# A change to a kernel

A Trainium2 kernel in raw Bass. Each change is traced through the code before it is run; then its result is given, and at the end why.

## The inputs

From the reference program:

~~~python
kernel_name = 'mk_adaln_ffn_d1_seqx_r4_7fd389'
~~~

The reference program's inputs, by name, type and shape:

~~~text
x: float32 [16, 256, 512]
cond_2048: float32 [16, 512]
L0_cond_Wq: float32 [256, 256]
L0_cond_Wk: float32 [256, 256]
L0_cond_Wv: float32 [256, 256]
L0_cond_b: float32 [1]
L0_ffn_w_gate_up: float32 [4096, 512]
L0_ffn_w_proj: float32 [512, 2048]
~~~

## The kernel

This version passes the check below. Parts that the changes do not touch are left out, as marked.

~~~python
from contextlib import ExitStack
import concourse.bass as bass
from concourse import mybir
F32 = mybir.dt.float32
F32R = mybir.dt.float32r
BF16 = mybir.dt.bfloat16
ALU = mybir.AluOpType
ACT = mybir.ActivationFunctionType
AX = mybir.AxisListType
P = 128
NB, C, T = 16, 256, 512
NH, DH = 16, 16
GH = 4
NG = NH // GH
CT, TT = C // P, T // P
UNITS = 2 * TT
FF, D = 2048, 512
FT, KT = FF // P, D // P
QUANT = 64
NEG_INF = -1e30
SCALE = 1.0 / DH ** 0.5
RMS_EPS = 1.1920928955078125e-07
MIN_SCALE = 1.0011717677116394e-08
ROUND_UP = 257.0 / 512.0
Q_PART = (0, 0, 0, 1, 1, 2)
K_PART = (0, 1, 2, 0, 1, 0)
NPROD = len(Q_PART)
ROW_BIAS = NPROD * DH
ROW_MAX = ROW_BIAS + 3
ROWS = ROW_MAX + 3
SHIFT = 2.0 ** 20
CHUNKS = 3
WG = T // QUANT
def wait(eng, sem, value, passed=None):
    if isinstance(value, int) and value <= 0:
        return
    eng.wait_ge(sem, value)
    if passed is not None and not isinstance(value, int):
        eng.sem_inc(passed, 1)
def attention(nc, x, mask, wq, wk, wv, b, w_gate_up, w_proj, parts_d, bias_d, y_d, wgu_d, wp_d):
    with ExitStack() as ctx:
        def sb(name, shape, dt=F32):
            return ctx.enter_context(nc.sbuf_tensor(name, shape, dt))
        def sem(name):
            return ctx.enter_context(nc.semaphore(name))
# ... lines 46 to 61 left out
        vx = sb("vx", [P, 2, TT, NH, 2 * DH])
# ... lines 63 to 66 left out
        probs = sb("probs", [P, TT, GH, T])
# ... lines 68 to 80 left out
        sc_ps = [ctx.enter_context(nc.psum_tensor(f"sc_ps{i}", [P, 2, T], F32)) for i in range(2)]
        mx_ps = [ctx.enter_context(nc.psum_tensor(f"mx_ps{i}", [P, T], F32)) for i in range(2)]
        av_ps = ctx.enter_context(nc.psum_tensor("av_ps", [P, T], F32))
        misc = ctx.enter_context(nc.psum_tensor("misc", [P, T], F32))
# ... lines 85 to 89 left out
        shift_in = sem("shift_in")
# ... lines 91 to 102 left out
        qkx_in = [sem("qkx_in0"), sem("qkx_in1")]
# ... lines 104 to 114 left out
        av_done = sem("av_done")
# ... lines 116 to 121 left out
        sp_passed = sem("sp_passed")
        pool_passed = sem("pool_passed")
# ... lines 124 to 132 left out
        def tasks(first, last):
            out = []
            for st in range(NG):
                if not (first and st == 0):
                    out.append((st, 2, "max", st - 1))
                if not last:
                    if st == 0:
                        out += [(st, 0, "qk", 0), (st, 4, "qk", 1), (st, 6, "qk", 2)]
                    if st == 1:
                        out += [(st, 0, "qk", 3)]
                    if st == 3:
                        out += [(st, 4, "v", 0), (st, 6, "v", 1)]
                if not first:
                    if st == 2:
                        out += [(st, 4, "y", 0), (st, 5, "y", 1), (st, 7, "y", 2)]
                    if st == 3:
                        out += [(st, 0, "y", 3)]
            return sorted(out, key=lambda t: (t[0], t[1]))
        def bodies(eng, body):
            body(0, 0, 0, True, False)
            with eng.Fori(0, (NB - 2) // 2) as n:
                body(2 * n + 1, n, 1, False, False)
                body(2 * n + 2, n + 1, 0, False, False)
            body(NB - 1, NB // 2 - 1, 1, False, True)
# ... lines 157 to 165 left out
            def load_x(batch, par):
                sp.dma_start(xs[:, par, :, :], x[batch].rearrange("(k p) t -> p k t", p=P)).then_inc(x_in[par], 16)
                sp.dma_start(mask_b[:, par, :], mask[bass.ds(batch, 1), :].broadcast_to([P, T])).then_inc(mask_in[par], 16)
            def load_w(batch):
                for c in range(2):
                    sp.dma_start(wf[:, c, :], w_gate_up.rearrange("(n c p) d -> n c p d", c=2, p=P)[batch, c]).then_inc(wf_in, 16)
                sp.dma_start(wf[:, 2, :], w_proj.rearrange("(n r) (q d) -> n (r q) d", n=NB, d=T)[batch]).then_inc(wf_in, 16)
# ... lines 173 to 178 left out
            def store_parts(batch, par, i):
                tile = 4 * batch + i
                wait(sp, qk_split, tile + 1, sp_passed)
                sp.dma_start(parts_d[par, i // 2, :, P * (i % 2):P * (i % 2) + P, :].rearrange("s c t -> c s t"),
                             parts[:, i % 2, :, :]).then_inc(parts_out[i % 2], 16)
# ... lines 184 to 192 left out
            def load_max(group, par, g):
                wait(sp, max_split, group + 1, sp_passed)
                for i in range(3):
                    sp.dma_start(qx[ROW_MAX + i:ROW_MAX + i + 1, par, GH * g:GH * g + GH, :],
                                 max_p[:, i, :]).then_inc(max_in, 16)
# ... lines 198 to 204 left out
            def body(batch, uses, par, first, last):
                group = 4 * batch
                if not first:
                    load_max(group - 1, 1 - par, NG - 1)
                if not isinstance(batch, int) or batch + 2 < NB:
                    wait(sp, v_ready, 2 * batch + 2, sp_passed)
                    load_x(batch + 2, par)
                if not last:
                    for i in (0, 1, 2):
                        store_parts(batch + 1, 1 - par, i)
                load_max(group, par, 0)
                if not last:
                    store_parts(batch + 1, 1 - par, 3)
                load_max(group + 1, par, 1)
                if not last:
                    wait(sp, scored, UNITS * group, sp_passed)
                    load_qkx(batch + 1, 1 - par)
                load_max(group + 2, par, 2)
                if not first:
                    wait(sp, y_done, 4 * batch, sp_passed)
                    sp.dma_start(y_d[batch - 1].rearrange("(k p) c -> p k c", p=P), y_s[:, :, :]).then_inc(y_out, 16)
                wait(sp, w_quant, CHUNKS * batch + CHUNKS, sp_passed)
                for c in range(2):
                    sp.dma_start(wgu_d.rearrange("(n c p) d -> n c p d", c=2, p=P)[batch, c], wq2[:, c, :]).then_inc(w_out, 16)
                sp.dma_start(wp_d.rearrange("(n r) (q d) -> n (r q) d", n=NB, d=T)[batch], wq2[:, 2, :]).then_inc(w_out, 16)
                if not last:
                    load_w(batch + 1)
# ... lines 232 to 272 left out
            def weights(batch, c):
                n = CHUNKS * batch + c
                wait(pool, w_big, n + 1, pool_passed)
                if c == 0:
                    wait(pool, w_out, 16 * CHUNKS * batch, pool_passed)
                v3 = [t[:, c, :].rearrange("p (g q) -> p g q", q=QUANT) for t in (wq1, wq2)]
                scale = wscale[:, c, :].unsqueeze(2).broadcast_to([P, WG, QUANT])
                pool.tensor_tensor(wq1[:, c, :], wbig[:, c, :], wsign[:, c, :], ALU.mult).then_inc(w_step, 1)
                wait(pool, w_step, 3 * n + 1)
                pool.tensor_tensor(v3[1], v3[0], scale, ALU.mult).then_inc(w_step, 1)
                wait(pool, w_step, 3 * n + 2)
                pool.tensor_tensor(wq1[:, c, :], wq2[:, c, :], wb[:, c, :], ALU.subtract).then_inc(w_step, 1)
                wait(pool, w_step, 3 * n + 3)
                pool.tensor_tensor(wq2[:, c, :], wb[:, c, :], wq1[:, c, :], ALU.add).then_inc(w_quant, 1)
# ... lines 287 to 289 left out
            def body(batch, uses, par, first, last):
                group = 4 * batch
                if not last:
                    split_qk(batch + 1, 0)
                if not first:
                    split_max(group - 1)
                if not last:
                    split_qk(batch + 1, 1)
                    split_qk(batch + 1, 2)
                    split_qk(batch + 1, 3)
                split_max(group)
                weights(batch, 0)
                split_max(group + 1)
                weights(batch, 1)
                split_max(group + 2)
                weights(batch, 2)
# ... lines 306 to 308 left out
        def _(act):
# ... lines 310 to 313 left out
            def copy_q(batch, i):
                wait(act, qk_ready, 4 * batch + i + 1)
                wait(act, qk_split, 4 * batch + i - 1)
                act.activation(qk_f[:, i % 2, :], misc[:, :], ACT.Copy).then_inc(qk_copied, 1)
            def lead(batch, i):
                tile = 4 * batch + i
                wait(act, qk_copied, tile + 1)
                wait(act, parts_out[i % 2], 32 * batch + 16 * (i // 2))
                act.activation(parts[:, i % 2, 0, :], qk_f[:, i % 2, :], ACT.Copy).then_inc(lead_done, 1)
            def copy_v(batch, par, i):
                wait(act, v_ready, 2 * batch + i + 1)
                for k in range(2):
                    act.activation(vx[:, par, 2 * i + k, :, 0:DH],
                                   misc[:, C * k:C * k + C].rearrange("p (h d) -> p h d", d=DH), ACT.Copy).then_inc(v_copied, 1)
            for i in range(4):
                if i < 2:
# ... lines 330 to 334 left out
            def copy_max(group):
                wait(act, max_turned, group + 1)
                wait(act, max_split, group)
                act.activation(max_f[:, :], misc[0:GH * TT, 0:P], ACT.Copy, scale=1.0 / SHIFT).then_inc(max_copied, 1)
            def exps(group, j):
                unit = UNITS * group + j
                k, half = j // 2, j % 2
                wait(act, scored, unit + 1)
                if half == 0:
                    wait(act, av_done, TT * (group - 1) + k + 1)
                act.activation(probs[:, k, 2 * half:2 * half + 2, :], sc_ps[j % 2][:, :, :], ACT.Exp).then_inc(exp_done, 1)
            def copy_av(group, g):
                wait(act, av_done, TT * group + TT)
                wait(act, y_turned, TT * (group - g) // NG if isinstance(group, int) else group - g)
                act.activation(av_s[:, g, :], av_ps[:, :], ACT.Copy).then_inc(av_copied, 1)
            def weights(batch, c):
                n = CHUNKS * batch + c
                wait(act, wf_in, 16 * CHUNKS * batch + 16 * CHUNKS)
                wait(act, w_quant, n - CHUNKS + 1)
                act.activation(wb[:, c, :], wf[:, c, :], ACT.Copy).then_inc(w_cast, 1)
                yield
                act.activation(wsign[:, c, :], wf[:, c, :], ACT.Sign).then_inc(w_cast, 1)
                yield
                act.activation(wmag[:, c, :], wf[:, c, :], ACT.Abs).then_inc(w_cast, 1)
            def step(batch, par, st, do_tasks, exp_group, av_group):
                chunk = weights(batch, st - 1) if st > 0 and do_tasks else iter(())
                for j in range(UNITS):
                    if exp_group is not None:
                        exps(exp_group, j)
                    if j in (1, 3, 5):
                        next(chunk, None)
                    if j == 2 and av_group is not None:
                        copy_av(av_group, (st + 1) % NG)
                    for (s, at, kind, i) in do_tasks:
                        if (s, at) != (st, j):
                            continue
                        if kind == "max":
                            copy_max(4 * batch + i)
                        elif kind == "qk":
                            if i < 2:
                                copy_q(batch + 1, i)
                            lead(batch + 1, i)
                        elif kind == "v":
                            copy_v(batch + 1, 1 - par, i)
            def body(batch, uses, par, first, last):
                for st in range(NG):
                    s = 4 * batch + st
                    step(batch, par, st, tasks(first, last),
                         None if first and st < 2 else s - 2, None if first and st < 3 else s - 3)
# ... lines 384 to 389 left out
        def _(dve):
            dve.memset(shift_row[:, :], SHIFT).then_inc(fills, 1)
            dve.memset(zero[:, :], 0.0).then_inc(fills, 1)
            dve.memset(vx[:, :, :, :, DH:2 * DH], 0.0).then_inc(v_fill, 1)
            dve.wait_ge(v_fill, 1)
            dve.memset(vx[:, :, :, :, DH:DH + 1], 1.0).then_inc(v_fill, 1)
# ... lines 396 to 412 left out
            def copy_k(batch, half, par, i):
                wait(dve, qk_ready, 4 * batch + i + 1)
                wait(dve, qk_split, 4 * batch + i - 1)
                wait(dve, mask_in[par], 16 * half + 16)
                dve.scalar_tensor_tensor(out=qk_f[:, i % 2, :], in0=misc[:, :], scalar=SCALE, in1=mask_b[:, par, :],
                                         op0=ALU.mult, op1=ALU.mult).then_inc(qk_copied, 1)
            copy_k(0, 0, 0, 2)
            copy_k(0, 0, 0, 3)
            def max_bank(s, par, i):
                n = GH * TT * s + i
                wait(dve, max_scored, n + 1)
                if i == 0:
                    wait(dve, max_turned, s - 1)
                dve.tensor_reduce(out=neg_max[:, par, i:i + 1], in_=mx_ps[i % 2][:, :], axis=AX.X, op=ALU.max,
                                  negate=True).then_inc(max_done, 1)
# ... lines 428 to 437 left out
            def weights(batch, c):
                n = CHUNKS * batch + c
                wait(dve, w_cast, 3 * n + 3)
                groups = wmag[:, c, :].rearrange("p (g q) -> p g q", q=QUANT)
                dve.tensor_reduce(out=wabs[:, c, :], in_=groups, axis=AX.X, op=ALU.add).then_inc(w_sum, 1)
                yield
                dve.wait_ge(w_sum, n + 1)
                dve.tensor_scalar(wscale[:, c, :], wabs[:, c, :], 1.0 / QUANT, MIN_SCALE, ALU.mult, ALU.max).then_inc(w_scale, 1)
                dve.wait_ge(w_scale, n + 1)
                dve.tensor_scalar(wlimit[:, c, :], wscale[:, c, :], ROUND_UP, None, ALU.mult).then_inc(w_limit, 1)
                yield
                dve.wait_ge(w_limit, n + 1)
                dve.tensor_tensor(wbig[:, c, :].rearrange("p (g q) -> p g q", q=QUANT), groups,
                                  wlimit[:, c, :].unsqueeze(2).broadcast_to([P, WG, QUANT]), ALU.is_gt).then_inc(w_big, 1)
            def body(batch, uses, par, first, last):
                chunk = iter(())
                for st in range(NG):
                    s = 4 * batch + st
                    for j in range(UNITS):
                        if j == 0:
                            for _ in chunk:
                                pass
                        if j == 6 and st > 0:
                            chunk = weights(batch, st - 1)
                            next(chunk)
                        if j == 7:
                            next(chunk, None)
                        max_bank(s, st % 2, 2 * j)
                        max_bank(s, st % 2, 2 * j + 1)
                        for (ts, at, kind, i) in tasks(first, last):
                            if (ts, at) != (st, j):
                                continue
                            if kind == "qk" and i >= 2:
                                copy_k(batch + 1, uses + par, 1 - par, i)
                            elif kind == "y":
                                y_tile(batch - 1, i)
                for _ in chunk:
                    pass
# ... lines 476 to 479 left out
        def _(pe):
            pe.wait_ge(ident_step, 2)
            pe.wait_ge(weights_in, 48)
            for i in range(3):
# ... lines 484 to 489 left out
                last.then_inc(wt_ready, 1)
            def project_qk(batch, half, par, i):
                wait(pe, x_in[par], 16 * half + 16)
                for k in range(CT):
                    last = pe.matmul(misc[:, :], w_t[:, i // 2, k, P * (i % 2):P * (i % 2) + P], xs[:, par, k, :],
                                     start=(k == 0), stop=(k == CT - 1))
                last.then_inc(qk_ready, 1)
            def project_v(batch, par, i):
                for a in range(2):
                    t0 = P * (2 * i + a)
                    for k in range(CT):
                        last = pe.matmul(misc[:, C * a:C * a + C], xs[:, par, k, t0:t0 + P], w_t[:, 2, k, :],
                                         start=(k == 0), stop=(k == CT - 1))
                last.then_inc(v_ready, 1)
            def turn_max(group, par):
                wait(pe, max_done, GH * TT * group + GH * TT)
                pe.transpose(misc[0:GH * TT, 0:P], neg_max[:, par, :], ident[:, :]).then_inc(max_turned, 1)
            def turn_y(i):
                for g in range(NG):
                    last = pe.transpose(misc[:, P * g:P * g + P], av_s[:, g, P * i:P * i + P], ident[:, :])
                last.then_inc(y_turned, 1)
            def after(kind, batch, i):
                if kind == "w":
                    pe.wait_ge(misc_free, i + 1)
                elif kind == "qk":
                    wait(pe, qk_copied, 4 * batch + i + 1)
                elif kind == "v":
                    wait(pe, v_copied, 4 * batch + 2 * i + 2)
                elif kind == "max":
                    wait(pe, max_copied, 4 * batch + i + 1)
                elif kind == "y":
                    wait(pe, y_done, TT * batch + i + 1)
            after("w", 0, 2)
            for i in range(4):
# ... lines 524 to 529 left out
            project_v(0, 0, 1)
            def step(batch, half, par, st, do_tasks, previous, exp, av, with_max, first=False):
                s = 4 * batch + st
                for j in range(UNITS):
                    k, hh = j // 2, j % 2
                    if exp:
                        group, g = s - 2, (st + 2) % NG
                        gpar = par if st >= 2 else 1 - par
                        unit = UNITS * group + j
                        if j == 0:
                            wait(pe, max_in, 48 * group + 48)
                        wait(pe, exp_done, unit - 1)
                        for h in range(2):
                            head = GH * g + 2 * hh + h
                            last = pe.matmul(sc_ps[j % 2][:, h, :], kx[0:ROWS, gpar, head, P * k:P * k + P],
                                             qx[0:ROWS, gpar, head, :], start=True, stop=True)
                        last.then_inc(scored, 1)
                    if with_max:
                        if st == 0 and j == 0:
                            if first:
                                pe.wait_ge(shift_in, 64)
                            wait(pe, qkx_in[par], 16 * (2 * NPROD + 1) * (half + 1))
                        max_bank(s, par, st, j // 2 * 4 + j % 2)
                    if j % 2 == 1:
                        ak = (j - 1) // 2 - 1
                        if (ak < 0 and av) or (ak >= 0 and exp):
                            lag = 3 if ak < 0 else 2
                            ak = TT - 1 if ak < 0 else ak
                            values(s - lag, (st - lag) % NG, par if st >= lag else 1 - par, ak,
                                   batch if st >= lag else batch - 1)
                        if with_max:
                            max_bank(s, par, st, j // 2 * 4 + 2)
                    for (ts, at, kind, i) in do_tasks:
                        if (ts, at) != (st, j):
                            continue
                        after(*previous)
                        if kind == "max":
                            turn_max(4 * batch + i, (st - 1) % 2)
                            previous = ("max", batch, i)
                        elif kind == "qk":
                            project_qk(batch + 1, half + par, 1 - par, i)
                            previous = ("qk", batch + 1, i)
                        elif kind == "v":
                            project_v(batch + 1, 1 - par, i)
                            previous = ("v", batch + 1, i)
                        elif kind == "y":
                            if i == 0:
                                wait(pe, av_copied, 4 * batch)
                            turn_y(i)
                            previous = ("y", batch - 1, i)
                    if j % 2 == 1 and with_max:
                        max_bank(s, par, st, j // 2 * 4 + 3)
                return previous
            def max_bank(s, par, st, i):
                h, q = i // TT, i % TT
                wait(pe, max_done, GH * TT * s + i - 1)
                pe.matmul(mx_ps[i % 2][:, :], qx[0:ROW_MAX, par, GH * st + h, P * q:P * q + P],
                          kx[0:ROW_MAX, par, GH * st + h, :], start=True, stop=True).then_inc(max_scored, 1)
            def values(group, g, par, k, batch):
                wait(pe, exp_done, UNITS * group + 2 * k + 2)
                if k == 0:
                    wait(pe, av_copied, group)
                    wait(pe, v_copied, 4 * batch + 4)
                for h in range(GH):
                    last = pe.matmul(av_ps[32 * h:32 * h + 32, :], vx[:, par, k, GH * g + h, :], probs[:, k, h, :],
                                     start=(k == 0), stop=(k == TT - 1), tile_position=(0, 32 * h))
                last.then_inc(av_done, 1)
            def body(batch, uses, par, first, last):
                order = tasks(first, last)
                previous = ("v", batch, 1) if not first else ("v", 0, 1)
                for st in range(NG):
                    previous = step(batch, uses, par, st, order, previous,
                                    not (first and st < 2), not (first and st < 3), True, first)
            bodies(pe, body)
            wait(pe, max_copied, 4 * NB - 1)
            turn_max(4 * NB - 1, 1)
            for st in range(2):
                step(NB, NB // 2, 0, st, [], None, True, True, False)
            values(4 * NB - 1, NG - 1, 1, TT - 1, NB - 1)
            wait(pe, max_copied, 4 * NB)
            wait(pe, av_copied, 4 * NB)
            for i in range(TT):
# ... lines 612 to 614 left out
def feed_forward(nc, x, y_d, wgu_d, wp_d, out):
    PAIRS = NB // 2
    N = 2 * C
    with ExitStack() as ctx:
        def sb(name, shape, dt=F32):
            return ctx.enter_context(nc.sbuf_tensor(name, shape, dt))
        def sem(name):
            return ctx.enter_context(nc.semaphore(name))
        wgu = sb("wgu", [P, KT, 2 * FF], F32R)
        wp = sb("wp", [P, FT, D], F32R)
        with ExitStack() as inner:
            ident_b = inner.enter_context(nc.sbuf_tensor("ident_b", [P, P], BF16))
            gu_n = inner.enter_context(nc.sbuf_tensor("gu_n", [P, 2 * FT, D], BF16))
            p_n = inner.enter_context(nc.sbuf_tensor("p_n", [P, KT, FF], BF16))
            banks = [inner.enter_context(nc.psum_tensor(f"wt_ps{i}", [P, KT, P], BF16)) for i in range(4)]
            idb = inner.enter_context(nc.semaphore("idb"))
            w_in = [inner.enter_context(nc.semaphore(f"w_in{i}")) for i in range(5)]
            turned = inner.enter_context(nc.semaphore("turned"))
            copied = [inner.enter_context(nc.semaphore(f"wcopied{i}")) for i in range(2)]
            block = inner.enter_context(nc.Block())
            TILES = 3 * FT
            Q = 2 * FT // 4
            @block.sync
            def _(sp):
                src = wgu_d.rearrange("(r p) d -> p r d", p=P)
                for i in range(4):
                    sp.dma_start(gu_n[:, Q * i:Q * i + Q, :], src[:, Q * i:Q * i + Q, :]).then_inc(w_in[i], 16)
                sp.dma_start(p_n[:, :, :], wp_d.rearrange("(r p) f -> p r f", p=P)).then_inc(w_in[4], 16)
            @block.gpsimd
            def _(pool):
                pool.memset(ident_b[:, :], 0.0).then_inc(idb, 1)
                pool.wait_ge(idb, 1)
                pool.affine_select(out=ident_b[:, :], in_=ident_b[:, :], compare_op=ALU.not_equal, fill=1.0, base=0,
                                   pattern=[[-1, P]], channel_multiplier=1).then_inc(idb, 1)
            @block.tensor
            def _(pe):
                pe.wait_ge(idb, 2)
                for t in range(TILES):
                    if t < 2 * FT and t % Q == 0:
                        pe.wait_ge(w_in[t // Q], 16)
                    if t == 2 * FT:
                        pe.wait_ge(w_in[4], 16)
                    if t >= 4:
                        pe.wait_ge(copied[t % 2], (t - 4) // 2 + 1)
                    for k in range(KT):
                        src = gu_n[:, t, P * k:P * k + P] if t < 2 * FT else p_n[:, k, P * (t - 2 * FT):P * (t - 2 * FT) + P]
                        last = pe.transpose(banks[t % 4][:, k, :], src, ident_b[:, :])
                    last.then_inc(turned, 1)
            def target(t):
                if t < 2 * FT:
                    return wgu[:, :, P * t:P * t + P]
                return wp[:, t - 2 * FT, :].rearrange("p (k d) -> p k d", k=KT)
            @block.scalar
            def _(act):
                for t in range(0, TILES, 2):
                    act.wait_ge(turned, t + 1)
                    act.activation(target(t), banks[t % 4][:, :, :], ACT.Copy).then_inc(copied[0], 1)
            @block.vector
            def _(dve):
                for t in range(1, TILES, 2):
                    dve.wait_ge(turned, t + 1)
                    dve.tensor_copy(target(t), banks[t % 4][:, :, :]).then_inc(copied[1], 1)
        yf = sb("yf", [P, KT, N])
        yh = sb("yh", [P, 2, KT, N], F32R)
        yl = sb("yl", [P, 2, KT, N], F32R)
        silu = sb("silu", [P, 2, N])
        h = sb("h", [P, 2, N])
        hh = sb("hh", [P, 2, N], F32R)
# ... lines 683 to 691 left out
        gate_ps = [ctx.enter_context(nc.psum_tensor(f"gate_ps{i}", [P, N], F32)) for i in range(2)]
        up_ps = [ctx.enter_context(nc.psum_tensor(f"up_ps{i}", [P, N], F32)) for i in range(2)]
        out_ps = [ctx.enter_context(nc.psum_tensor(f"out_ps{i}", [P, D], F32)) for i in range(4)]
        y_in = sem("y_in")
        y_lead = sem("y_lead")
        y_split = sem("y_split")
        x_in = sem("xt_in")
        gate_ready = sem("gate_ready")
        up_ready = sem("up_ready")
# ... lines 701 to 714 left out
        sp_passed = sem("sp_passed")
        pool_passed = sem("pool_passed")
        block = ctx.enter_context(nc.Block())
        @block.sync
        def _(sp):
            def load_y(n):
                for a in range(2):
                    sp.dma_start(yf[:, :, C * a:C * a + C],
                                 y_d.rearrange("(n a) (k p) c -> n a p k c", a=2, p=P)[n, a]).then_inc(y_in, 16)
            def load_x(n):
                sp.dma_start(xt[:, :, :], x.rearrange("(n a) (k p) d -> n p (a k) d", a=2, p=P)[n]).then_inc(x_in, 16)
            def store(n):
                wait(sp, res_done, 4 * n + 8, sp_passed)
                sp.dma_start(out.rearrange("(n a) (k p) d -> n p (a k) d", a=2, p=P)[n], res[:, :, :]).then_inc(res_out, 16)
            load_y(0)
            load_x(0)
            sp.wait_ge(y_split, 1)
            load_y(1)
            with sp.Fori(0, PAIRS - 2) as n:
                store(n)
                load_x(n + 1)
                wait(sp, y_split, n + 2, sp_passed)
                load_y(n + 2)
            store(PAIRS - 2)
            load_x(PAIRS - 1)
            store(PAIRS - 1)
            sp.wait_ge(res_out, 16 * PAIRS)
        @block.gpsimd
        def _(pool):
            pool.memset(ones[:, :], 1.0).then_inc(ones_done, 1)
            pool.memset(power[:, :], -0.5).then_inc(ones_done, 1)
            pool.wait_ge(ones_done, 2)
            def split_y(n, par):
                wait(pool, y_in, 32 * n + 32, pool_passed)
                wait(pool, up_ready, FT * (n - 1), pool_passed)
                pool.tensor_copy(yh[:, par, :, :], yf[:, :, :]).then_inc(y_lead, 1)
                wait(pool, y_lead, n + 1)
                pool.tensor_tensor(yl[:, par, :, :], yf[:, :, :], yh[:, par, :, :], ALU.subtract).then_inc(y_split, 1)
            def add_squares(n, par):
                for f in range(FT):
                    wait(pool, sq_done, FT * n + f + 1, pool_passed)
                    if f == 0:
                        wait(pool, ssq_summed, n - 1, pool_passed)
                        pool.tensor_copy(ssq[:, par, :], sq[:, f % 2, :]).then_inc(ssq_done, 1)
                    else:
                        wait(pool, ssq_done, FT * n + f)
                        pool.tensor_tensor(ssq[:, par, :], ssq[:, par, :], sq[:, f % 2, :], ALU.add).then_inc(ssq_done, 1)
                    if f in (1, 5):
                        yield
            def inverse(n):
                wait(pool, inv_step, n + 1, pool_passed)
                wait(pool, res_done, 4 * n + 4)
                pool.tensor_tensor(inv[:, 1, :], inv[:, 0, :], power[:, :], ALU.pow).then_inc(inv_done, 1)
            def body(n, par, first=False, last=False):
                between = add_squares(n, par)
                next(between)
                if not first:
                    inverse(n - 1)
                next(between)
                if not last:
                    split_y(n + 1, 1 - par)
                for _ in between:
                    pass
            split_y(0, 0)
            body(0, 0, first=True)
            with pool.Fori(0, (PAIRS - 2) // 2) as n:
                body(2 * n + 1, 1)
                body(2 * n + 2, 0)
            body(PAIRS - 1, 1, last=True)
            inverse(PAIRS - 1)
        @block.scalar
        def _(act):
            def copy_raw(n):
                for i in (0, 1, 2, 3):
                    wait(act, proj_used, FT * n + FT)
                    wait(act, res_done, 4 * n + i + 1)
                    act.activation(raw[:, i, :], out_ps[i][:, :], ACT.Copy).then_inc(raw_done, 1)
            def tile(n, f):
                t = FT * n + f
                wait(act, gate_ready, t + 1)
                wait(act, h_done, t - 1)
                act.activation(silu[:, f % 2, :], gate_ps[f % 2][:, :], ACT.Silu).then_inc(silu_done, 1)
            def lead(n, f):
                t = FT * n + f
                wait(act, h_done, t + 1)
                wait(act, proj_used, t - 1)
                act.activation(hh[:, f % 2, :], h[:, f % 2, :], ACT.Copy).then_inc(hh_done, 1)
                wait(act, ssq_done, t - 1)
                act.activation(sq[:, f % 2, :], h[:, f % 2, :], ACT.Square).then_inc(sq_done, 1)
            def body(n, par, first=False):
                for f in range(FT):
                    tile(n, f)
                    if f == 1 and not first:
                        pass
                    lead(n, f)
                    if f == 0 and not first:
                        copy_raw(n - 1)
            body(0, 0, True)
            with act.Fori(0, (PAIRS - 2) // 2) as n:
                body(2 * n + 1, 1)
                body(2 * n + 2, 0)
            body(PAIRS - 1, 1)
            copy_raw(PAIRS - 1)
        @block.vector
        def _(dve):
            def tile(n, f):
                t = FT * n + f
                wait(dve, silu_done, t + 1)
                wait(dve, up_ready, t + 1)
                wait(dve, sq_done, t - 1)
                wait(dve, hl_done, t - 1)
                dve.tensor_tensor(h[:, f % 2, :], up_ps[f % 2][:, :], silu[:, f % 2, :], ALU.mult).then_inc(h_done, 1)
                wait(dve, hh_done, t + 1)
                dve.tensor_tensor(hl[:, f % 2, :], h[:, f % 2, :], hh[:, f % 2, :], ALU.subtract).then_inc(hl_done, 1)
            def inverse(n, par):
                wait(dve, ssq_summed, n + 1)
                wait(dve, inv_done, n)
                dve.tensor_scalar(inv[:, 0, :], out_ps[0][:, 0:4], 1.0 / FF, RMS_EPS, ALU.mult, ALU.add).then_inc(inv_step, 1)
            def finish(n, i):
                if i == 0:
                    wait(dve, inv_done, n + 1)
                    wait(dve, x_in, 16 * n + 16)
                    wait(dve, res_out, 16 * n)
                wait(dve, raw_done, 4 * n + i + 1)
                dve.scalar_tensor_tensor(out=res[:, i, :], in0=raw[:, i, :], scalar=inv[:, 1, i:i + 1], in1=xt[:, i, :],
                                         op0=ALU.mult, op1=ALU.add).then_inc(res_done, 1)
            def body(n, par, first=False):
                for f in range(FT):
                    tile(n, f)
                    if not first:
                        if f == 1:
                            inverse(n - 1, 1 - par)
                        if 2 <= f < 6:
                            finish(n - 1, f - 2)
            dve.memset(res[:, 0, 0:1], 0.0).then_inc(res_done, 4)
            body(0, 0, True)
            with dve.Fori(0, (PAIRS - 2) // 2) as n:
                body(2 * n + 1, 1)
                body(2 * n + 2, 0)
            body(PAIRS - 1, 1)
            inverse(PAIRS - 1, 1)
            for i in range(4):
                finish(PAIRS - 1, i)
        @block.tensor
        def _(pe):
            pe.wait_ge(ones_done, 2)
            def sum_squares(n, par):
                wait(pe, ssq_done, FT * n + FT)
                wait(pe, raw_done, 4 * n + 4)
                for i in range(4):
                    last = pe.matmul(out_ps[0][:, i:i + 1], ssq[:, par, P * i:P * i + P], ones[:, :], start=True, stop=True)
                last.then_inc(ssq_summed, 1)
            def project(n, f):
                t = FT * n + f
                wait(pe, hl_done, t + 1)
                for i in (1, 2, 3, 0):
                    if f == 0 and i == 1:
                        wait(pe, raw_done, 4 * n)
                    if f == 0 and i == 0:
                        wait(pe, inv_step, n)
                    for part in (hh, hl):
                        last = pe.matmul(out_ps[i][:, :], part[:, f % 2, P * i:P * i + P], wp[:, f, :],
                                         start=(f == 0 and part is hh), stop=(f == FT - 1 and part is hl))
                last.then_inc(proj_used, 1)
            def body(n, par, first=False):
                wait(pe, y_split, n + 1)
                for f in range(FT):
                    t = FT * n + f
                    wait(pe, h_done, t - 1)
                    for col, bank, ready in ((0, gate_ps, gate_ready), (FF, up_ps, up_ready)):
                        for k in range(KT):
                            for part in (yh, yl):
                                last = pe.matmul(bank[f % 2][:, :], wgu[:, k, col + P * f:col + P * f + P], part[:, par, k, :],
                                                 start=(k == 0 and part is yh), stop=(k == KT - 1 and part is yl))
                        last.then_inc(ready, 1)
                    if f == 0:
                        if not first:
                            project(n - 1, FT - 1)
                    else:
                        if f == 1 and not first:
                            sum_squares(n - 1, 1 - par)
                        project(n, f - 1)
            body(0, 0, True)
            with pe.Fori(0, (PAIRS - 2) // 2) as n:
                body(2 * n + 1, 1)
                body(2 * n + 2, 0)
            body(PAIRS - 1, 1)
            project(PAIRS - 1, FT - 1)
            sum_squares(PAIRS - 1, 1)
def adaln_ffn(nc, x, mask, wq, wk, wv, b, w_gate_up, w_proj, out):
    parts_d = nc.dram_tensor("parts_d", [2, 2, 3, C, T], BF16, kind="Internal").ap()
    bias_d = nc.dram_tensor("bias_d", [NB, 3, T], BF16, kind="Internal").ap()
    y_d = nc.dram_tensor("y_d", [NB, T, C], F32, kind="Internal").ap()
    wgu_d = nc.dram_tensor("wgu_d", [2 * FF, D], BF16, kind="Internal").ap()
    wp_d = nc.dram_tensor("wp_d", [D, FF], BF16, kind="Internal").ap()
    attention(nc, x, mask, wq, wk, wv, b, w_gate_up, w_proj, parts_d, bias_d, y_d, wgu_d, wp_d)
    feed_forward(nc, x, y_d, wgu_d, wp_d, out)
_INS = ["x", "cond_2048", "L0_cond_Wq", "L0_cond_Wk", "L0_cond_Wv", "L0_cond_b", "L0_ffn_w_gate_up", "L0_ffn_w_proj"]
_OUTS = [((16, 256, 512), "float32")]
def kernel(**inputs):
# ... lines 915 to 920 left out
    for name in _INS:
        a = _np.ascontiguousarray(inputs[name])
        arrays[f"in_{name}_dram"] = a
        args.append(nc.dram_tensor(f"in_{name}_dram", a.shape, _mybir.dt.from_np(a.dtype), kind="ExternalInput").ap())
    for i, (shape, dtype) in enumerate(_OUTS):
        dt = _mybir.dt.from_np(_np.dtype(dtype))
        args.append(nc.dram_tensor(f"out_{i}_dram", shape, dt, kind="ExternalOutput").ap())
# ... lines 928 to 932 left out
~~~

## The check

Each version is built for the chip and then run in the instruction-level simulator with its race detector on. The run must end, and the outputs must be finite and agree with the reference within bounds. A version can fail by a data race, a semaphore race, a deadlock, NaN or inf, wrong values, a read of memory that it has not written, or a refusal by the build. The simulator fills memory that was never written with NaN and refuses most reads of bytes that still belong to an earlier tile.

## Change 1, to the kernel above

~~~diff
--- before.py
+++ after.py
@@ -14,6 +14,7 @@
 NG = NH // GH
 CT, TT = C // P, T // P
 UNITS = 2 * TT
+AV_LAG = 4
 FF, D = 2048, 512
 FT, KT = FF // P, D // P
 QUANT = 64
@@ -144,9 +145,9 @@
                         out += [(st, 4, "v", 0), (st, 6, "v", 1)]
                 if not first:
                     if st == 2:
-                        out += [(st, 4, "y", 0), (st, 5, "y", 1), (st, 7, "y", 2)]
+                        out += [(st, 5, "y", 0), (st, 7, "y", 1)]
                     if st == 3:
-                        out += [(st, 0, "y", 3)]
+                        out += [(st, 0, "y", 2), (st, 1, "y", 3)]
             return sorted(out, key=lambda t: (t[0], t[1]))
         def bodies(eng, body):
             body(0, 0, 0, True, False)
@@ -341,10 +342,10 @@
                 k, half = j // 2, j % 2
                 wait(act, scored, unit + 1)
                 if half == 0:
-                    wait(act, av_done, TT * (group - 1) + k + 1)
+                    wait(act, av_done, UNITS * (group - 1) + 2 * k + 2)
                 act.activation(probs[:, k, 2 * half:2 * half + 2, :], sc_ps[j % 2][:, :, :], ACT.Exp).then_inc(exp_done, 1)
             def copy_av(group, g):
-                wait(act, av_done, TT * group + TT)
+                wait(act, av_done, UNITS * group + UNITS)
                 wait(act, y_turned, TT * (group - g) // NG if isinstance(group, int) else group - g)
                 act.activation(av_s[:, g, :], av_ps[:, :], ACT.Copy).then_inc(av_copied, 1)
             def weights(batch, c):
@@ -359,12 +360,12 @@
             def step(batch, par, st, do_tasks, exp_group, av_group):
                 chunk = weights(batch, st - 1) if st > 0 and do_tasks else iter(())
                 for j in range(UNITS):
+                    if j == AV_LAG - 1 and av_group is not None:
+                        copy_av(av_group, (st + 1) % NG)
                     if exp_group is not None:
                         exps(exp_group, j)
-                    if j in (1, 3, 5):
+                    if j in (1, 5, 6):
                         next(chunk, None)
-                    if j == 2 and av_group is not None:
-                        copy_av(av_group, (st + 1) % NG)
                     for (s, at, kind, i) in do_tasks:
                         if (s, at) != (st, j):
                             continue
@@ -457,11 +458,9 @@
                         if j == 0:
                             for _ in chunk:
                                 pass
-                        if j == 6 and st > 0:
+                        if j == 7 and st > 0:
                             chunk = weights(batch, st - 1)
                             next(chunk)
-                        if j == 7:
-                            next(chunk, None)
                         max_bank(s, st % 2, 2 * j)
                         max_bank(s, st % 2, 2 * j + 1)
                         for (ts, at, kind, i) in tasks(first, last):
@@ -530,8 +529,22 @@
             project_v(0, 0, 1)
             def step(batch, half, par, st, do_tasks, previous, exp, av, with_max, first=False):
                 s = 4 * batch + st
+                if with_max and st == 0:
+                    if first:
+                        pe.wait_ge(shift_in, 64)
+                    wait(pe, qkx_in[par], 16 * (2 * NPROD + 1) * (half + 1))
+                def probs_times_v():
+                    a = j - AV_LAG
+                    lag = 3 if a < 0 else 2
+                    if av if a < 0 else exp:
+                        values(s - lag, (st - lag) % NG, par if st >= lag else 1 - par, a % UNITS,
+                               batch if st >= lag else batch - 1)
                 for j in range(UNITS):
                     k, hh = j // 2, j % 2
+                    if with_max:
+                        max_bank(s, par, st, 2 * j)
+                    if j == AV_LAG - 1:
+                        probs_times_v()
                     if exp:
                         group, g = s - 2, (st + 2) % NG
                         gpar = par if st >= 2 else 1 - par
@@ -545,20 +558,9 @@
                                              qx[0:ROWS, gpar, head, :], start=True, stop=True)
                         last.then_inc(scored, 1)
                     if with_max:
-                        if st == 0 and j == 0:
-                            if first:
-                                pe.wait_ge(shift_in, 64)
-                            wait(pe, qkx_in[par], 16 * (2 * NPROD + 1) * (half + 1))
-                        max_bank(s, par, st, j // 2 * 4 + j % 2)
-                    if j % 2 == 1:
-                        ak = (j - 1) // 2 - 1
-                        if (ak < 0 and av) or (ak >= 0 and exp):
-                            lag = 3 if ak < 0 else 2
-                            ak = TT - 1 if ak < 0 else ak
-                            values(s - lag, (st - lag) % NG, par if st >= lag else 1 - par, ak,
-                                   batch if st >= lag else batch - 1)
-                        if with_max:
-                            max_bank(s, par, st, j // 2 * 4 + 2)
+                        max_bank(s, par, st, 2 * j + 1)
+                    if j != AV_LAG - 1:
+                        probs_times_v()
                     for (ts, at, kind, i) in do_tasks:
                         if (ts, at) != (st, j):
                             continue
@@ -577,22 +579,23 @@
                                 wait(pe, av_copied, 4 * batch)
                             turn_y(i)
                             previous = ("y", batch - 1, i)
-                    if j % 2 == 1 and with_max:
-                        max_bank(s, par, st, j // 2 * 4 + 3)
                 return previous
             def max_bank(s, par, st, i):
                 h, q = i // TT, i % TT
                 wait(pe, max_done, GH * TT * s + i - 1)
                 pe.matmul(mx_ps[i % 2][:, :], qx[0:ROW_MAX, par, GH * st + h, P * q:P * q + P],
                           kx[0:ROW_MAX, par, GH * st + h, :], start=True, stop=True).then_inc(max_scored, 1)
-            def values(group, g, par, k, batch):
+            def values(group, g, par, a, batch):
+                k, half = a // 2, a % 2
                 wait(pe, exp_done, UNITS * group + 2 * k + 2)
-                if k == 0:
+                if a == 0:
                     wait(pe, av_copied, group)
                     wait(pe, v_copied, 4 * batch + 4)
+                cols = slice(T // 2 * half, T // 2 * (half + 1))
                 for h in range(GH):
-                    last = pe.matmul(av_ps[32 * h:32 * h + 32, :], vx[:, par, k, GH * g + h, :], probs[:, k, h, :],
-                                     start=(k == 0), stop=(k == TT - 1), tile_position=(0, 32 * h))
+                    last = pe.matmul(av_ps[32 * h:32 * h + 32, cols], vx[:, par, k, GH * g + h, :], probs[:, k, h, cols],
+                                     start=(a == 0), stop=(k == TT - 1), tile_position=(0, 32 * h),
+                                     skip_group_check=True)
                 last.then_inc(av_done, 1)
             def body(batch, uses, par, first, last):
                 order = tasks(first, last)
@@ -605,7 +608,8 @@
             turn_max(4 * NB - 1, 1)
             for st in range(2):
                 step(NB, NB // 2, 0, st, [], None, True, True, False)
-            values(4 * NB - 1, NG - 1, 1, TT - 1, NB - 1)
+            for a in range(UNITS - AV_LAG, UNITS):
+                values(4 * NB - 1, NG - 1, 1, a, NB - 1)
             wait(pe, max_copied, 4 * NB)
             wait(pe, av_copied, 4 * NB)
             for i in range(TT):
@@ -622,6 +626,23 @@
             return ctx.enter_context(nc.semaphore(name))
         wgu = sb("wgu", [P, KT, 2 * FF], F32R)
         wp = sb("wp", [P, FT, D], F32R)
+        yf = sb("yf", [P, KT, N])
+        yh = sb("yh", [P, 2, KT, N], F32R)
+        yl = sb("yl", [P, 2, KT, N], F32R)
+        y_in = sem("y_in")
+        y_lead = sem("y_lead")
+        y_split = sem("y_split")
+        def load_y(sp, n):
+            for a in range(2):
+                sp.dma_start(yf[:, :, C * a:C * a + C],
+                             y_d.rearrange("(n a) (k p) c -> n a p k c", a=2, p=P)[n, a]).then_inc(y_in, 16)
+        def lead_y(act, n, par, k):
+            if k == 0:
+                wait(act, y_in, 32 * n + 32)
+            act.activation(yh[:, par, k, :], yf[:, k, :], ACT.Copy).then_inc(y_lead, 1)
+        def rest_y(pool, n, par, k):
+            wait(pool, y_lead, KT * n + k + 1)
+            pool.tensor_tensor(yl[:, par, k, :], yf[:, k, :], yh[:, par, k, :], ALU.subtract).then_inc(y_split, 1)
         with ExitStack() as inner:
             ident_b = inner.enter_context(nc.sbuf_tensor("ident_b", [P, P], BF16))
             gu_n = inner.enter_context(nc.sbuf_tensor("gu_n", [P, 2 * FT, D], BF16))
@@ -636,6 +657,7 @@
             Q = 2 * FT // 4
             @block.sync
             def _(sp):
+                load_y(sp, 0)
                 src = wgu_d.rearrange("(r p) d -> p r d", p=P)
                 for i in range(4):
                     sp.dma_start(gu_n[:, Q * i:Q * i + Q, :], src[:, Q * i:Q * i + Q, :]).then_inc(w_in[i], 16)
@@ -646,6 +668,8 @@
                 pool.wait_ge(idb, 1)
                 pool.affine_select(out=ident_b[:, :], in_=ident_b[:, :], compare_op=ALU.not_equal, fill=1.0, base=0,
                                    pattern=[[-1, P]], channel_multiplier=1).then_inc(idb, 1)
+                for k in range(KT):
+                    rest_y(pool, 0, 0, k)
             @block.tensor
             def _(pe):
                 pe.wait_ge(idb, 2)
@@ -666,6 +690,8 @@
                 return wp[:, t - 2 * FT, :].rearrange("p (k d) -> p k d", k=KT)
             @block.scalar
             def _(act):
+                for k in range(KT):
+                    lead_y(act, 0, 0, k)
                 for t in range(0, TILES, 2):
                     act.wait_ge(turned, t + 1)
                     act.activation(target(t), banks[t % 4][:, :, :], ACT.Copy).then_inc(copied[0], 1)
@@ -674,9 +700,6 @@
                 for t in range(1, TILES, 2):
                     dve.wait_ge(turned, t + 1)
                     dve.tensor_copy(target(t), banks[t % 4][:, :, :]).then_inc(copied[1], 1)
-        yf = sb("yf", [P, KT, N])
-        yh = sb("yh", [P, 2, KT, N], F32R)
-        yl = sb("yl", [P, 2, KT, N], F32R)
         silu = sb("silu", [P, 2, N])
         h = sb("h", [P, 2, N])
         hh = sb("hh", [P, 2, N], F32R)
@@ -692,9 +715,6 @@
         gate_ps = [ctx.enter_context(nc.psum_tensor(f"gate_ps{i}", [P, N], F32)) for i in range(2)]
         up_ps = [ctx.enter_context(nc.psum_tensor(f"up_ps{i}", [P, N], F32)) for i in range(2)]
         out_ps = [ctx.enter_context(nc.psum_tensor(f"out_ps{i}", [P, D], F32)) for i in range(4)]
-        y_in = sem("y_in")
-        y_lead = sem("y_lead")
-        y_split = sem("y_split")
         x_in = sem("xt_in")
         gate_ready = sem("gate_ready")
         up_ready = sem("up_ready")
@@ -717,24 +737,18 @@
         block = ctx.enter_context(nc.Block())
         @block.sync
         def _(sp):
-            def load_y(n):
-                for a in range(2):
-                    sp.dma_start(yf[:, :, C * a:C * a + C],
-                                 y_d.rearrange("(n a) (k p) c -> n a p k c", a=2, p=P)[n, a]).then_inc(y_in, 16)
             def load_x(n):
                 sp.dma_start(xt[:, :, :], x.rearrange("(n a) (k p) d -> n p (a k) d", a=2, p=P)[n]).then_inc(x_in, 16)
             def store(n):
                 wait(sp, res_done, 4 * n + 8, sp_passed)
                 sp.dma_start(out.rearrange("(n a) (k p) d -> n p (a k) d", a=2, p=P)[n], res[:, :, :]).then_inc(res_out, 16)
-            load_y(0)
+            load_y(sp, 1)
             load_x(0)
-            sp.wait_ge(y_split, 1)
-            load_y(1)
             with sp.Fori(0, PAIRS - 2) as n:
                 store(n)
                 load_x(n + 1)
-                wait(sp, y_split, n + 2, sp_passed)
-                load_y(n + 2)
+                wait(sp, y_split, KT * (n + 2), sp_passed)
+                load_y(sp, n + 2)
             store(PAIRS - 2)
             load_x(PAIRS - 1)
             store(PAIRS - 1)
@@ -744,13 +758,7 @@
             pool.memset(ones[:, :], 1.0).then_inc(ones_done, 1)
             pool.memset(power[:, :], -0.5).then_inc(ones_done, 1)
             pool.wait_ge(ones_done, 2)
-            def split_y(n, par):
-                wait(pool, y_in, 32 * n + 32, pool_passed)
-                wait(pool, up_ready, FT * (n - 1), pool_passed)
-                pool.tensor_copy(yh[:, par, :, :], yf[:, :, :]).then_inc(y_lead, 1)
-                wait(pool, y_lead, n + 1)
-                pool.tensor_tensor(yl[:, par, :, :], yf[:, :, :], yh[:, par, :, :], ALU.subtract).then_inc(y_split, 1)
-            def add_squares(n, par):
+            def add_squares(n, par, more):
                 for f in range(FT):
                     wait(pool, sq_done, FT * n + f + 1, pool_passed)
                     if f == 0:
@@ -759,23 +767,23 @@
                     else:
                         wait(pool, ssq_done, FT * n + f)
                         pool.tensor_tensor(ssq[:, par, :], ssq[:, par, :], sq[:, f % 2, :], ALU.add).then_inc(ssq_done, 1)
-                    if f in (1, 5):
+                    if f == 1:
                         yield
+                    if more and 5 <= f < 5 + KT:
+                        if f == 5:
+                            wait(pool, up_ready, FT * n)
+                        rest_y(pool, n + 1, 1 - par, f - 5)
             def inverse(n):
                 wait(pool, inv_step, n + 1, pool_passed)
                 wait(pool, res_done, 4 * n + 4)
                 pool.tensor_tensor(inv[:, 1, :], inv[:, 0, :], power[:, :], ALU.pow).then_inc(inv_done, 1)
             def body(n, par, first=False, last=False):
-                between = add_squares(n, par)
+                between = add_squares(n, par, not last)
                 next(between)
                 if not first:
                     inverse(n - 1)
-                next(between)
-                if not last:
-                    split_y(n + 1, 1 - par)
                 for _ in between:
                     pass
-            split_y(0, 0)
             body(0, 0, first=True)
             with pool.Fori(0, (PAIRS - 2) // 2) as n:
                 body(2 * n + 1, 1)
@@ -801,19 +809,21 @@
                 act.activation(hh[:, f % 2, :], h[:, f % 2, :], ACT.Copy).then_inc(hh_done, 1)
                 wait(act, ssq_done, t - 1)
                 act.activation(sq[:, f % 2, :], h[:, f % 2, :], ACT.Square).then_inc(sq_done, 1)
-            def body(n, par, first=False):
+            def body(n, par, first=False, last=False):
                 for f in range(FT):
                     tile(n, f)
-                    if f == 1 and not first:
-                        pass
                     lead(n, f)
+                    if not last and 4 <= f < 4 + KT:
+                        if f == 4:
+                            wait(act, up_ready, FT * n)
+                        lead_y(act, n + 1, 1 - par, f - 4)
                     if f == 0 and not first:
                         copy_raw(n - 1)
             body(0, 0, True)
             with act.Fori(0, (PAIRS - 2) // 2) as n:
                 body(2 * n + 1, 1)
                 body(2 * n + 2, 0)
-            body(PAIRS - 1, 1)
+            body(PAIRS - 1, 1, last=True)
             copy_raw(PAIRS - 1)
         @block.vector
         def _(dve):
@@ -877,7 +887,7 @@
                                          start=(f == 0 and part is hh), stop=(f == FT - 1 and part is hl))
                 last.then_inc(proj_used, 1)
             def body(n, par, first=False):
-                wait(pe, y_split, n + 1)
+                wait(pe, y_split, KT * n + KT)
                 for f in range(FT):
                     t = FT * n + f
                     wait(pe, h_done, t - 1)
~~~

### Trace

1. Hunks in order.
 - `AV_LAG = 4` is added.
 - `tasks`: the y turns move to stage 2 units 5 and 7, and stage 3 units 0 and 1.
 - ACT `exps` and `copy_av`: `av_done` now counts 8 per group.
 - ACT `step`: `copy_av` moves to the head of j=3; weight casts go to j 1, 5, 6.
 - DVE `body`: the weight chunk starts at j=7 and finishes at the next j=0.
 - PE `step`: the `qkx_in` and `shift_in` waits move to the stage head; `max_bank` takes 2j and 2j+1; `probs_times_v` calls `values` per half.
 - PE `values`: 256-column halves of bank `av_ps`, `start=(a == 0)`. The tail runs a = 4..7.
 - FFN: `yf`, `yh`, `yl` and three semaphores move ahead of `inner`. `load_y(0)` and the first split move into the transpose block.
 - SP: `load_y(sp, 1)` comes first; `y_split` is counted by 4.
 - Pool: `rest_y` at f 5..8. ACT: `lead_y` at f 4..7. PE waits `KT * n + KT`.

2. Does one start over two halves lose a sum? `av_ps` is [128, 512] fp32, one bank; each h owns one quadrant. a=0 has start and clears the whole bank in that quadrant, then writes columns 0:256. a=1 has no start and finds columns 256:512 clear, so it overwrites. a=2..7 add where the bits are set. The Trainium skill's PSUM page gives exactly this zero region, and it says `last_mm` has no observable effect on hardware, so there stop on both a=6 and a=7 is harmless. The sums are right.

3. Is `probs` overwritten early? Probability tile k is read by a=2k and 2k+1, so `av_done` must reach 8(group-1)+2k+2, the number waited for. For group 0, k=3 it is 0 and is skipped; for group 1, k=0 it is 2. At stage s, PE issues a=4..7 of s-3 at j=0..3 and a=0..3 of s-2 at j=4..7. ACT exps at j=0, 2, 4, 6 need counts +2, +4, +6, +8; by j=2 PE has reached +7, and a=7 precedes the scores of j=3. All are reachable.

4. Is there a cycle at `copy_av`? At j=3 ACT waits for `UNITS * group + UNITS`. PE reaches a=7 before its j=3 scores, needing only exps of s-3. Then a=0 at j=4 waits `av_copied` ≥ s-2, and the j=4 scores need exps through j=2; both precede it on ACT. `y_turned` for g=0 at stage 3 needs the y turn of unit 1, which does not need ACT past j=3. No cycle.

5. Do the moved y turns and weight casts hold? y 0 at stage 2 j=5 needs `av_copied` 4·batch, already waited at j=4. Every turn after y 0 waits `y_done` of the one before, and the `max` at stage 3 j=2 waits the last. `y_tile` is left out, but its call follows the same task list. The casts end at j=6 and DVE reduces at j=7; of DVE, PE needs only earlier work to reach j=6. The loop's end drains the chunk.

6. Does the moved `qkx_in` wait starve PE? The load for the batch is issued in the preceding body after `scored` ≥ UNITS·group and the max load of group+1, both finished by stage 2 there. `load_qkx` is partly unseen; the printed order places it earlier, so the head of the stage can pass.

7. Space in the transpose block: `wgu` 65,536 + `wp` 32,768 + y buffers 8,192+16,384+16,384 + `ident_b` 256 + `gu_n` 32,768 + `p_n` 16,384 = 188,672 bytes, well under 208 KiB. ACT writing F32R by Copy is a form the kernel already uses for `hh`.

8. First split. SP adds 32 to `y_in`, ACT waits 32 and writes `yh[:, 0, k]`, and Pool waits `y_lead` 1..4. The next block then starts `load_y(sp, 1)`, giving `y_in` 64. The end of the block stands between, as it already does between ACT's `wgu` copies and PE's reads. Closed.

9. Buffer reuse of `yh` and `yl`: writing pair n+1 reuses parity of n-1. Both ACT and Pool wait `up_ready` ≥ 16n, after the last matmul of body n-1 that reads them. Closed.

10. When does `yf` for n+1 arrive, now that ACT itself waits for it? Body 0: `lead_y(act, 1, ...)` waits `y_in` ≥ 64, met by the two unconditional loads. Body 1: at f=4, after `tile(1, 4)` and `lead(1, 4)`, ACT runs `lead_y(act, 2, 0, 0)` and waits `y_in` ≥ 32·2+32 = 96. The third pair of DMAs is `load_y(sp, n + 2)` in SP's trip n=0.

11. SP in trip 0 runs in order: `store(0)` first, with `wait(sp, res_done, 4 * n + 8, sp_passed)`, that is `res_done` ≥ 8. Then `load_x(1)`, the `y_split` ≥ 8 wait (pair 1 split in body 0), and only then `load_y(2)`. `res_done` starts at 4 from the memset, and each `finish` adds 1. So 8 requires `finish(0, 3)`.

12. DVE body 1 runs `tile(n, f)` and then `finish(n - 1, f - 2)` for f = 2..5. `finish(0, 3)` comes at f=5, after `tile(1, 5)`. That tile begins with `wait(dve, silu_done, t + 1)`, t = 21, so 22. The 22nd silu is ACT's `tile(1, 5)`, one trip of f after the blocked `lead_y` at f=4.

13. Could anything else break the circle? ACT has issued silu for t ≤ 20, so `silu_done` stops at 21. DVE stops before its f=5 product, with `finish` 0..2 done: `res_done` stops at 7. SP stays at 8 needed, `y_in` stays at 64, ACT needs 96. No other printed line increments `res_done` or `y_in`. The old code put this wait on Pool after its f=5 square; ACT could still supply silu 5, so DVE reached `finish(0, 3)`. The move to ACT one f earlier loses that slack.

14. Middle trip: body n waits `y_in` 32n+64, SP needs `res_done` 4n+4, and `finish(n-1, 3)` is again behind silu 5. Body 7 has `last=True` and no such wait, but it is never reached.

15. Weighing: the attention changes close on counts and zero regions. The circle ACT → SP → DVE → ACT in FFN body 1 depends on no timing and occurs on every schedule. The forecast is a hang at the second pair.

Verdict before the run: it deadlocks (chance of passing: 3 in 100).

### Result

The version deadlocked.

~~~text
DeadlockException: Deadlock detected!
simulate(): machine quiescent with 41 timeline(s) still parked — deadlock:
  core 0 I-6001: parked on SemWait { wait: SyncWait { sync_type: semaphore, id: 179, ant_name: Some("res_done"), wait_mode: sem_ge_reg, wait_value: None, wait_reg: Some("SP_tmp_5998") }, receive_overhead_ns: 0 }
  core 0 I-6151: parked on SemWait { wait: SyncWait { sync_type: semaphore, id: 171, ant_name: Some("sq_done"), wait_mode: sem_ge_reg, wait_value: None, wait_reg: Some("Pool_tmp_6148") }, receive_overhead_ns: 8 }
  core 0 I-6645: parked on SemWait { wait: SyncWait { sync_type: semaphore, id: 152, ant_name: Some("y_in"), wait_mode: sem_ge_reg, wait_value: None, wait_reg: Some("Activation_tmp_6642") }, receive_overhead_ns: 8 }
  core 0 I-7308: parked on SemWait { wait: SyncWait { sync_type: semaphore, id: 167, ant_name: Some("silu_done"), wait_mode: sem_ge_reg, wait_value: None, wait_reg: Some("DVE_tmp_7304") }, receive_overhead_ns: 11 }
  core 0 I-8352: parked on SemWait { wait: SyncWait { sync_type: semaphore, id: 170, ant_name: Some("hl_done"), wait_mode: sem_ge_reg, wait_value: None, wait_reg: Some("PE_tmp_8349") }, receive_overhead_ns: 29 }
[cut]
~~~

## Trying a fix

Steps 10 to 13 found it: Activation parked on `y_in` is `lead_y` at f=4, SP on `res_done` is `store`, DVE on `silu_done` is `tile(1, 5)`. The repair here is to let ACT finish `tile` and `lead` of f=5 before that wait.

~~~diff
--- before.py
+++ after.py
@@ -814,8 +814,8 @@
                     tile(n, f)
                     lead(n, f)
-                    if not last and 4 <= f < 4 + KT:
-                        if f == 4:
+                    if not last and 5 <= f < 5 + KT:
+                        if f == 5:
                             wait(act, up_ready, FT * n)
-                        lead_y(act, n + 1, 1 - par, f - 4)
+                        lead_y(act, n + 1, 1 - par, f - 5)
                     if f == 0 and not first:
                         copy_raw(n - 1)
~~~

ACT now gives silu 22 and `hh` of f=5 before waiting for `y_in` 96, so DVE reaches `finish(0, 3)`, `res_done` becomes 8 and SP loads pair 2. Pool's `rest_y` at f=5 waits only for `y_lead`, and nothing in the released chain needs Pool past its f=5 square. Reuse counts and space are unchanged. The remaining risk is a race or wrong value in later pairs that the hang hid. Chance of passing: 88 in 100.

The patched version passed the check.

The run confirms that the circle is gone and that later pairs bring no race or wrong value; the patched version was not run on a chip. The patch cures the fault: `tile(n, 5)` and `lead(n, 5)` now precede the `y_in` wait. It gives up the one-tile lead of ACT's split over Pool's `rest_y`; both now start at f=5, the earliest f that breaks the circle while `store` stays ahead of the load and `finish` keeps its place on DVE.

## Why change 1 failed

The deciding rule is from the code: each engine's stream stops at its wait, so work placed behind a wait cannot help to release it. Before the change the wait for a later pair's load stood in Pool's `split_y`, after the f=5 square, and ACT's stream stayed free to feed the store. No timing enters, so a chip would hang too (not run).

The trace in hindsight. The forecast of a hang was right, and steps 10 to 13 decided it; their counts recount correctly. Step 14's general counts also hold. Step 4 says too little where it has PE reach a=7 "needing only exps of s-3": the scores of j=2 stand before it and wait for `exp_done` of 8(s-2)+1, the j=0 exp of s-2. ACT issues that exp before `copy_av`, so the step's conclusion stands.

Step 6 rests partly on the left-out `load_qkx` and step 5 on the left-out `y_tile`.

The patched version keeps the attention changes and the moved buffers, so its pass settles in the simulator the doubts closed in steps 2 to 9. It does not settle them for a chip.

To carry over. When a wait for a load moves to another engine or to an earlier place, walk the issuing queue back from that load: if a store or any other wait ahead of it needs results that the waiting engine feeds, directly or through other engines, only later in its own stream, the queues form a circle.
